# A change to a kernel

A Trainium2 kernel in raw Bass. Each change is traced through the code before it is run; then its result is given, and at the end why.

## The inputs

From the reference program:

~~~python
kernel_name = 'mk_gnn_preln_d1_gnn_r8_93fdd7'
_drawn_inputs = setup_inputs
def setup_inputs(seed: int=0):
    np.random.seed(seed)
    _w = jnp.asarray
    def _rec_inputs():
        import jax
        import jax.numpy as jnp
        _gk = jax.random.key(seed)
        x = -0.000202 + 1 * jax.random.normal(jax.random.fold_in(_gk, 1), (6250, 128), jnp.float32)
        _s = jax.random.randint(jax.random.fold_in(_gk, 2), (100000,), 0, 6250, jnp.int32)
        _d = jax.random.randint(jax.random.fold_in(_gk, 3), (100000,), 0, 6250, jnp.int32)
        _loop = jnp.arange(6250, dtype=jnp.int32)
        src = jnp.concatenate([_s, _d, _loop])
        dst = jnp.concatenate([_d, _s, _loop])
        _o = jnp.argsort(dst, stable=True)
        src = src[_o]
        dst = dst[_o]
        edge_type_3 = jax.random.randint(jax.random.fold_in(_gk, 12), (206250,), 0, 3, jnp.int32)
        node_type_3 = jax.random.randint(jax.random.fold_in(_gk, 13), (6250,), 0, 3, jnp.int32)
        return (x, src, dst, edge_type_3, node_type_3)
    x, src, dst, edge_type_3, node_type_3 = _rec_inputs()
    def _L0_gnn_setup():
        import jax, jax.numpy as jnp
        import numpy as np
        N_NODES = 6250
        N_EDGES = 100000
        D = 128
        T = 3
        NODE_IN = D + T * D
        key = jax.random.key(seed)
        ks = jax.random.split(key, 8)
        scale = 0.05
        return {'node_feature': jax.random.normal(ks[0], (N_NODES, D), jnp.float32), 'W_e': jax.random.normal(ks[1], (T, D, D), jnp.float32) * scale, 'b_e': jnp.zeros((T, D), jnp.float32), 'W_n': jax.random.normal(ks[2], (T, D, NODE_IN), jnp.float32) * scale, 'b_n': jnp.zeros((T, D), jnp.float32), 'edge_src': jax.random.randint(ks[3], (N_EDGES,), 0, N_NODES, jnp.int32), 'edge_dst': jax.random.randint(ks[4], (N_EDGES,), 0, N_NODES, jnp.int32), 'edge_type': jax.random.randint(ks[5], (N_EDGES,), 0, T, jnp.int32), 'node_type': jax.random.randint(ks[6], (N_NODES,), 0, T, jnp.int32)}
    _L0_gnn_all = _L0_gnn_setup()
    _L0_gnn_in = {k: v for k, v in _L0_gnn_all.items() if k in ('W_e', 'b_e', 'W_n', 'b_n')}
    del _L0_gnn_all
    return {'x': x, 'src': src, 'dst': dst, 'edge_type_3': edge_type_3, 'node_type_3': node_type_3, 'L0_gnn_W_e': _L0_gnn_in['W_e'], 'L0_gnn_b_e': _L0_gnn_in['b_e'], 'L0_gnn_W_n': _L0_gnn_in['W_n'], 'L0_gnn_b_n': _L0_gnn_in['b_n']}
def setup_inputs(seed=0):
    import zlib
    import numpy as np
    out = dict(_drawn_inputs(seed))
    spreads = {'L0_gnn_b_e': (0.0, 0.1), 'L0_gnn_b_n': (0.0, 0.1)}
    factors = {}
    for name, (base, spread) in spreads.items():
        noise = np.random.default_rng([zlib.crc32(name.encode()), seed]).standard_normal(out[name].shape)
        drawn = base * np.exp(spread * noise) if base else spread * noise
        out[name] = jnp.asarray(drawn.astype(out[name].dtype))
    for name, factor in factors.items():
        out[name] = (out[name] * factor).astype(out[name].dtype)
    return out
~~~

## The kernel

This version passes the check below. Parts that the changes do not touch are left out, as marked.

~~~python
import concourse.bass as bass
from concourse import mybir
from contextlib import ExitStack
F32 = mybir.dt.float32
I32 = mybir.dt.int32
BF16 = mybir.dt.bfloat16
F16 = mybir.dt.float16
I16 = mybir.dt.int16
ALU = mybir.AluOpType
ACT = mybir.ActivationFunctionType
AX_X = mybir.AxisListType.X
P = 128
T = 3
EPS = 1e-5
TPG = 4
GE = TPG * P
UN = 4
HN = 8
MN = 8
CHUNKS = (8, 24)
XB = 4
DEVIATE = (6, 23)
FAR = 1 << 20
PAD_SRC = 2666666
PAD_TYPE = -T * PAD_SRC
BATCHES = 26
BW = 2
WT = 15
WE = WT * P
LEAD = 12
SLOTS = 5
OFF = (0, 3, 9, 11)
WID = (8, 8, 7, 9)
WS = 9
MID = 9
WG = 20
D_OFF = (0, 4, 9, 13, 17, 21, 25, 29, 33, 36, 40, 44, 47, 51, 55)
D_WID = (9, 9, 7, 7, 7, 7, 6, 6, 6, 8, 8, 7, 9, 9, 9)
D_WS = 9
D_MID = 27
D_AT = (0, 7, 12)
ROUND = 12582912.0
SL = 64
CUT = (0, 10, 20, 29, 39, 47, 56, 64)
UNITS = ((0, 1), (2, 3), (4, 5, 6))
OWN = ((0, 1, 2, 3), (5, 6, 7, 8), (10, 11, 12, 13, 14))
CROSS = (4, 9)
BG = BW * len(UNITS)
HALF = 64
LEFT = 16
HB = 49
HOTS = 3
WIDE = 8
WAKE = 10
MC = 7
SLOPE = 15.5
SLACK = 64
AHEAD = 72
UNIT = 2.0 ** 24
LANE = (1.0, 16.0, 256.0)
FIELD = (0x00F, 0x0F0, 0x700)
DIGS = 4
RING_S = 6
RING_D = 6
def build(nc, x, src, dst, etype, ntype, w_e, b_e, w_n, b_n, out):
    N, D = x.shape
    E = src.shape[0]
    NB = -(-N // P)
    NF = N // P
    NR = N - NF * P
    NR16 = NR // 16 * 16
    G = -(-E // GE)
    GF = E // GE
    ER = E - GF * GE
    TD = T * D
    NW = BATCHES * BW
    E0 = E - NW * WE
    LR = LEAD + NW
    GD = -(-E0 // GE)
    NS = GD
    SF = E0 // GE
    SR = E0 - SF * GE
    PIECES = len(CUT) - 1
    NQ = T * BATCHES
    NP = D // P + T
    PW = 3 * D + 2
    BP = T * MC
    SB_ = 2
    GB = SB_ + 1
    ES = SB_ * GE
    WC = (WT + 1) // 2
    EW = ES + WC * P
    JT = HB * D_WS
    COUNT = (P, GD - P)
    assert D == P and NR and ER and GF == G - 1 and NB == MC * 7 and NB == HB
    assert SF == GD - 1 and SR and LR <= HALF and LR % 16 == 0 and BW * SL <= 128 and max(D_WID) == D_WS and WT % 2 == 1
    assert HB * max(z - a for a, z in zip(CUT, CUT[1:])) <= 512 and CUT[-1] == SL
    assert EW % 4 == 0 and OFF[-1] + WS == WG and D_OFF[-1] + D_WS == SL and JT < 2048
    assert BW * WE * LANE[-1] < UNIT and SLOPE * G * 1.0 <= N and P < GD <= 2 * P
    table = nc.dram_tensor("message_table", [NB * P, TD], F32, kind="Internal").ap()
    table_rows = table.rearrange("n (t d) -> (n t) d", t=T)
    own_hT = nc.dram_tensor("own_hT", [NB, D, P], F32, kind="Internal").ap()
    D0, D1 = 1, NS - 7
    def group_at(s):
        return NS - 1 - s
    PART = [(b, t) for t in range(T) for b in range(2)] + [(b, t) for b in range(2, BATCHES) for t in range(T)]
    Q_OF = {part: q for q, part in enumerate(PART)}
    DENSE = [("build", k) for k in range(BG)]
# ... lines 109 to 116 left out
    SPLIT = (-1, -1, -1, 0, 0, 1, 1, 2, 3, 3, 4, 5, 5, 6, 7, 7, 8, 9, 9, 10, 11)
    FIRST_USE = {Q_OF[0, m // MC] * MC + m % MC: m for m in range(BP)}
    def splits_at(s):
        return [m for m in range(BP) if SPLIT[m] == s]
    EARLY = BG
    SIZE = {"prod": 3, "finish": 9}
    BUILD_SIZE = (2, 2, 3)
    def size(piece):
        kind, i = piece
        return BUILD_SIZE[i % 3] if kind == "build" else SIZE[kind]
# ... lines 127 to 140 left out
    def reach_s(g):
        return (SLOPE * g - SLACK - MID) // P, (SLOPE * g + AHEAD + WG - 1) // P
    def reach_d(w):
        first = SLOPE / TPG * (E0 // P + w * WT)
        return (first - SLACK - D_MID) // P, (first + AHEAD + SL - 1) // P
    def touches(g, i):
        return reach_s(g)[0] <= i <= reach_s(g)[1]
    def wide_touches(w, i):
        return reach_d(w)[0] <= i <= reach_d(w)[1]
# ... lines 150 to 162 left out
    HAND = dealt([])
    for _ in range(6):
        HAND = dealt([f + 1 for f in plan(HAND)[4]])
    PROD_STEP, LAST, READY, ORDER, FIN = plan(HAND)
    def pieces(s):
        return HAND.get(s, [])
    LATE = [j for j in range(NB) if FIN[j] > LAST[NQ - 2] + 2]
    SECOND = LATE[1::2]
    def bank_last(j):
        return max([k for k in range(j) if (k in SECOND) == (j in SECOND)], default=None)
    STEPS = FIN[-1] + 3
    BLOCK_AT = {i: FIN[j] for j, i in enumerate(ORDER)}
    def gone(i, s):
        return i < 0 or i >= NB or BLOCK_AT[i] <= s - 2
    def finished(s):
        return len([f for f in FIN if f <= s - 2])
    def ring_bases():
        base, at, moves, top = int(reach_s(group_at(0))[1]) - RING_S + 1, {}, {}, int(reach_s(group_at(0))[1])
        for s in range(NS):
            low, high = (max(int(v), 0) for v in reach_s(group_at(s)))
            while gone(top, s) and top > high:
                top -= 1
            if low < base:
                new = top - RING_S + 1
                assert new <= low and new < base, (s, low, top, base)
                moves[s] = (base, new, [(i - base, i - new) for i in range(top, base - 1, -1)], (0, base - new))
                base = new
            assert high < base + RING_S
            at[s] = base
        return at, moves
    def wide_bases():
        base, at, moves, first, seen = int(reach_d(0)[0]), {}, {}, int(reach_d(0)[0]), 0
        for b in range(BATCHES):
            s = LAST[Q_OF[b, 0]] + 2
            low, high = int(reach_d(b * BW)[0]), int(reach_d(b * BW + BW - 1)[1])
            while gone(first, s) and first < low:
                first += 1
            if high >= base + RING_D:
# ... lines 201 to 207 left out
    BASE_S, MOVES_S = ring_bases()
    BASE_D, MOVES_D = wide_bases()
    assert not {0, 1} & set(MOVES_D)
    MOVED_AT = sorted([(s, "s", s) for s in MOVES_S] + [(LAST[Q_OF[b, 0]] + 2, "d", b) for b in MOVES_D])
    ADD_S, ADD_D, THROUGH, MOVED = [], [], [], {}
    n = 0
    for s in range(STEPS):
# ... lines 215 to 225 left out
        if s < NS:
            n += 1
            ADD_S.append(n)
        THROUGH.append(n)
    def places(j):
        i, step, out, wait = ORDER[j], FIN[j] + 1, [], THROUGH[READY[ORDER[j]]]
        moved = [(kind, k) for s, kind, k in MOVED_AT if s <= step]
        if any(touches(g, i) for g in range(NS)):
            out.append(("s", i - BASE_S[min(step, NS - 1)]))
        if any(wide_touches(w, i) for w in range(NW)):
            out.append(("d", i - BASE_D[max(b for b in range(BATCHES) if b == 0 or LAST[Q_OF[b, 0]] + 2 <= step)]))
        return out, max([wait] + [MOVED[m] for m in moved])
    def sums_of(s):
        return [q for q in range(NQ) if LAST[q] + 1 == s]
    def turns_of(s):
        return [q for q in range(NQ) if LAST[q] + 1 == s]
    def adds_of(s):
        return [q for q in range(NQ) if LAST[q] + 2 == s]
    def fin_at(s):
        return [j for j in range(NB) if FIN[j] == s]
    SWITCH = min(p for p in range(NQ * MC) if PROD_STEP[p] >= SPLIT[-1] + 3)
    def slot_of(p):
        return p % 2 if p < SWITCH else p % DIGS
    SLOT_USER = [max([o for o in range(max(p - 2 * DIGS, 0), p) if slot_of(o) == slot_of(p)], default=None)
                 for p in range(NQ * MC)]
    LEFT_OVER, COMING = {}, {}
# ... lines 252 to 262 left out
    CHECK = LAST[NQ - 1] + 2
    with ExitStack() as ctx:
        def sb(name, shape, dt=F32):
            return ctx.enter_context(nc.sbuf_tensor(name, shape, dt))
        def sem(name):
            return ctx.enter_context(nc.semaphore(name))
        ring_s = sb("ring_s", [P, T, LEFT + RING_S * P])
        ring_d = sb("ring_d", [P, T, RING_D * P])
        ring = {"s": ring_s[:, :, LEFT:], "d": ring_d[:, :, :]}
        mem = sb("mem", [P, T * NB * PW // 2])
        planes = mem[:, :].bitcast(BF16).rearrange("p (t h w) -> p t h w", t=T, h=NB)
        raw = mem[:, :].rearrange("p (t h w) -> p t h w", t=T, h=NB)[:, :, :, D // 2:D // 2 + D]
        def chunk(m):
            return m // MC, slice(m % MC * MC, (m % MC + 1) * MC)
# ... lines 277 to 279 left out
        def prep(a, k):
            return a[:, k * EW:(k + 1) * EW]
        def near(a):
            return a[:, 0:ES].rearrange("p (b j) -> p b j", b=SB_)
        def far(a):
            return a[:, ES:EW]
        FW = EW - ES
        SPARE_AT = EW + 4 * FW
        EDGES_AT = SPARE_AT + 7 * TD + 8 * P
# ... lines 289 to 297 left out
        AB = HB * BW * SL
        KEPT = [u for own in OWN for u in own]
        JW = HB * sum(D_WID[u] for u in KEPT)
        JAT = {u: HB * sum(D_WID[v] for v in KEPT if v < u) for u in KEPT}
        JB = max(AB, NB * D)
        arena = sb("arena", [P, JB + -(-JW // 2)])
        counts = [arena[:, a * AB // 2:(a + 1) * AB // 2].bitcast(I16).rearrange("p (h c) -> p h c", h=HB)
                  for a in range(2)]
        jhot = arena[:, JB:].bitcast(BF16)
        xb = arena[:, 0:NB * D]
        wn_raw = arena[:, NB * D:NB * D + T * NP * D].rearrange("p (t i) -> p t i", t=T)
        lhot = sb("lhot", [P, len(KEPT), P], BF16)
        jmid = {u: sb(f"jmid{u}", [P, 1, HB * D_WID[u]], BF16) for u in CROSS}
        lmid = {u: sb(f"lmid{u}", [P, 1, P], BF16) for u in CROSS}
        onehot = sb("onehot", [P, 4, TPG, T * WS])
        iota_c = sb("iota_c", [P, 1])
        iota_j = sb("iota_j", [P, HB * D_WS], F16)
        iota_l = sb("iota_l", [P, P], F16)
        ident = sb("ident", [P, P])
# ... lines 317 to 338 left out
        consts_at = 7 * TD + 6 * P
        off_v = spare[:, consts_at:consts_at + WC]
        wid_v = spare[:, consts_at + WC:consts_at + 2 * WC]
        upper = spare[:, consts_at + 2 * WC:consts_at + 2 * WC + 1]
        firsts = spare[:, consts_at + 2 * WC + 1:consts_at + 2 * WC + 4]
        fields = sb("fields", [P, DIGS * MC * P // 2])
        dig = fields[:, :].bitcast(I16).rearrange("p (s h c) -> p s h c", s=DIGS, h=MC)
        dig_f = fields[:, :].bitcast(F16).rearrange("p (s h c) -> p s h c", s=DIGS, h=MC)
        weT = fields[:, 0:TD]
        be_all = fields[:, TD:TD + TD // 2].bitcast(BF16)
        wnT = sb("wnT", [P, NP, TD])
        bn_all = sb("bn_all", [P, TD], BF16)
        ones = sb("ones", [P, P], BF16)
        pick = sb("pick", [3, 2])
        ntT = sb("ntT", [P, NB])
        mask = sb("mask", [P, T, NB])
        stats = sb("stats", [P, 4, 6])
        mv = sb("mv", [P, NB, 2])
        std = sb("std", [P, NB])
        rstd = sb("rstd", [P, NB])
        nbias = sb("nbias", [P, NB])
        eps = sb("eps", [P, 1])
        zero = sb("zero", [P, 1])
        warm = sb("warm", [P, 1])
        work = mem[:, EDGES_AT + 5 * EW:EDGES_AT + 5 * EW + 4 * TD + 12 * D]
        msg = work[:, 0:4 * TD].rearrange("p (s t) -> p s t", s=4)
        more = rows[:, SB_:SLOTS, :, :].rearrange("p s u d -> p (s u d)")
        def msg_at(i):
            s = i % MN
            return msg[:, s, :] if s < UN else more[:, (s - UN) * TD:(s - UN + 1) * TD]
        h = work[:, 4 * TD:4 * TD + 4 * D].rearrange("p (s d) -> p s d", s=4)
        hT = work[:, 4 * TD + 4 * D:4 * TD + 12 * D].rearrange("p (s d) -> p s d", s=HN)
        own = sb("own", [P, 8 * D])
        xr = own[:, 0:4 * D].rearrange("p (s d) -> p s d", s=4)
        hT_own = own[:, 4 * D:8 * D].rearrange("p (s d) -> p s d", s=4)
        rest_of = [m[:, 0:MC * D].rearrange("p (h d) -> p h d", h=MC) for m in (fields[:, MC * D:], own)]
        fb_h_own = fields[:, 0:D]
        fb_hT_own = fields[:, D:2 * D]
        slots = sb("slots", [BW * SL, 2, D])
        seen = mv[:, :, :].rearrange("p h k -> p (h k)")[:, 0:NQ]
        seen_all = sb("seen_all", [BW * SL, 1])
        seen_ok = sb("seen_ok", [1, 2])
        ps = [ctx.enter_context(nc.psum_tensor(f"ps{i}", [P, 512], F32)) for i in range(8)]
        psT = ps[0:2]
        psH = [ps[2], ps[3], ps[6], ps[7]]
        psE = ps[4:6]
        psS = ps[0]
        psI = ps[1]
        psB = ps[2:5]
        psQ = ps[5:7]
        psF = ps[7]
        def sums_bank(j):
            return psQ[(NQ - 2) % 2] if j in SECOND else psF
        edges_in = sem("edges_in")
        x_in = [sem(f"x_in{i}") for i in range(3)]
        we_in = sem("we_in")
        wn_in = sem("wn_in")
        bias_in = sem("bias_in")
        small_in = sem("small_in")
        zeroed = sem("zeroed")
        consts = sem("consts")
        windows = sem("windows")
        lead_ok = sem("lead_ok")
        ident_ok = sem("ident_ok")
        types_ok = sem("types_ok")
        bias_ok = sem("bias_ok")
        pads = sem("pads")
        xpad = sem("xpad")
        dv = sem("dv")
        w_t = sem("w_t")
        w_c = sem("w_c")
        stat = sem("stat")
        var_ok = sem("var_ok")
        std_ok = sem("std_ok")
        norm_ok = sem("norm_ok")
        idx_ok = sem("idx_ok")
        key_ok = sem("key_ok")
        jkey_ok = sem("jkey_ok")
        low_ok = sem("low_ok")
        turn_t = sem("turn_t")
        turn_a = sem("turn_a")
        turn_d = sem("turn_d")
        ok_all = sem("ok_all")
        ctl_ok = sem("ctl_ok")
        acc_zero = sem("acc_zero")
        h_ok = sem("h_ok")
        h_t = sem("h_t")
        hT_ok = sem("hT_ok")
        tab_mm = sem("tab_mm")
        tab_msg = [sem(f"tab_msg{i}") for i in range(UN)]
        tab_out = [sem(f"tab_out{i}") for i in range(MN)]
        landed = [sem(f"landed{i}") for i in range(SLOTS)]
        hot_ok = sem("hot_ok")
        grp_mm = sem("grp_mm")
        acc_add = sem("acc_add")
        m_in = [sem(f"m_in{i}") for i in range(MC)]
        m_top = sem("m_top")
        m_rest = sem("m_rest")
        m_mid = sem("m_mid")
        m_low = sem("m_low")
# ... lines 439 to 442 left out
        d_build = sem("d_build")
        d_count = sem("d_count")
        d_prod = sem("d_prod")
        d_sum = sem("d_sum")
# ... lines 447 to 477 left out
        ROWS_OUT = [16 * len(range(s, NB, MN)) for s in range(MN)]
        SETS = "AAAAAADDDADAADADA"
        IDX, LOW, KEY, PAIR, OK, TYP = 4, 6, 7, 9, 15, 16
        TURN_AT = (22, 24, 26, 28, 30, 32, 34, 36, 41, 42, 43, 44, 45, 46, 47)
        SHARED = 35
        ZEROED = [(one, t, a) for one in (ring_s, ring_d) for t in range(T) for a in range(0, one.shape[2], GE)]
        EDGE_LOADS = 3 * 6 + 4
        G16 = (SF - P) // 16 * 16
        CUTS = (0,) + CHUNKS + (NB,)
        X_PARTS = -(-(NF - CHUNKS[1]) // XB)
        def blk(i):
            return slice(i * D, (i + 1) * D)
        def act_has(i):
            return i % 2 == 0 or i < SHARED
        def wide_keys(to, m):
            n = 2 * TPG
            b = (m - PAIR) // 3
            return (to[:, :, b * n:(b + 1) * n].rearrange("p w (c h) -> p c h w", h=2),
                    psE[m % 2][:, :].rearrange("p (c h w) -> p c h w", h=2, w=HALF)[:, :, :, LEAD:LR])
        def bank_of(i, p):
            return i // 3 * PIECES + p
        def set_sem(m):
            e = SETS[m]
            return turn_a if e == "A" else turn_d, SETS[:m + 1].count(e)
        block = ctx.enter_context(nc.Block())
        @block.sync
        def _(sp):
            def load_x_rows(a, b, c):
                sp.dma_start(xb[:, a * D:b * D],
                             x[a * P:b * P, :].rearrange("(b p) d -> p b d", p=P)).then_inc(x_in[c], 16)
            arrays = ((e_src, src), (e_typ, etype), (e_dst, dst))
            def first_groups(to, e0):
                sp.dma_start(near(to)[0:P, 0, :], e0[0:P * GE]
                             .rearrange("(r j) -> r j", j=GE)).then_inc(edges_in, 16)
            def more_groups(to, e0):
                sp.dma_start(near(to)[0:G16, 1, :], e0[P * GE:(P + G16) * GE]
                             .rearrange("(r j) -> r j", j=GE)).then_inc(edges_in, 16)
            def last_groups(to, e0):
                sp.dma_start(near(to)[G16:SF - P, 1, :], e0[(P + G16) * GE:SF * GE]
                             .rearrange("(r j) -> r j", j=GE)).then_inc(edges_in, 16)
                sp.dma_start(near(to)[SF - P:GD - P, 1, 0:SR], e0[SF * GE:E0]
                             .rearrange("(r j) -> r j", r=1)).then_inc(edges_in, 16)
            def dense_tiles(e0):
                return e0[E0 - LEAD * WE:E].rearrange("(w u j) -> w u j", u=WT, j=P)
            def dense_rows(to, e0):
                here = far(to).rearrange("p (c j) -> p c j", j=P)
                for h in range(2):
                    sp.dma_start(here[h * HALF:h * HALF + LR, 0:WC - h, :],
                                 dense_tiles(e0)[:, h:WT:2, :]).then_inc(edges_in, 16)
# ... lines 527 to 558 left out
            def load_planes(m):
                if m >= MC:
                    sp.wait_ge(m_top, m - MC + 1)
                t, at = chunk(m)
                sp.dma_start(raw[:, t, at, :], table[at.start * P:at.stop * P, t * D:(t + 1) * D]
                             .rearrange("(h p) d -> p h d", p=P)).then_inc(m_in[m % MC], 16)
            def load_x(j):
                i = ORDER[j]
                if j >= 4:
                    sp.wait_ge(o_st[j % 4], 16 * (j // 4))
                n = min(P, N - i * P)
                sp.dma_start(xr[0:n, j % 4, :], x[i * P:i * P + n, :]).then_inc(x_ld[j % 4], 16)
                sp.dma_start(hT_own[:, j % 4, :], own_hT[i, :, :]).then_inc(hT_ld[j % 4], 16)
            def store(j):
                i = ORDER[j]
                sp.wait_ge(fin_ok, j + 1)
                n = min(P, N - i * P)
                sp.dma_start(out[i * P:i * P + n, :], xr[0:n, j % 4, :]).then_inc(o_st[j % 4], 16)
# ... lines 577 to 590 left out
        def _(pool):
# ... lines 592 to 602 left out
            pool.iota(bound[:, SB_:GB], [[0, 1]], base=E0 // P - LEAD * WT, channel_multiplier=WT,
                      allow_small_or_imprecise_dtypes=True).then_inc(consts, 1)
            pool.iota(iota_j[:, :], [[1, HB * D_WS]], base=1, channel_multiplier=0,
                      allow_small_or_imprecise_dtypes=True).then_inc(consts, 1)
            pool.iota(iota_l[:, :], [[1, P]], base=1, channel_multiplier=0,
# ... lines 608 to 646 left out
        def _(pe):
            n = [0]
            def weight(a):
                if n[0] >= 2:
                    pe.wait_ge(w_c, n[0] - 1)
                pe.transpose(psT[n[0] % 2][:, 0:P], a, ident[:, :]).then_inc(w_t, 1)
                n[0] += 1
            pe.wait_ge(consts, 6)
            for k in range(WAKE):
                pe.matmul(psE[k % 2][:, 0:HB * WIDE], iota_l[:, :], iota_j[:, 0:HB * WIDE], start=True, stop=True)
            pe.wait_ge(ident_ok, 1)
            pe.wait_ge(we_in, 16)
            for t in range(T):
                weight(we_raw[:, t, :])
            def tr(i):
                pe.wait_ge(h_ok, i + 1)
                pe.transpose(psT[i % 2][:, 0:P], h[:, i % UN, :], ident[:, :]).then_inc(h_t, 1)
            def mm(i):
# ... lines 665 to 675 left out
                pe.matmul(psH[s][:, 0:TD], hT[:, i % HN, :], weT[:, :], start=False, stop=True).then_inc(tab_mm, 1)
            def turn(m, n, cols):
                if m >= 2:
                    pe.wait_ge(*set_sem(m - 2))
                for u in range(n):
                    t = pe.transpose(psE[m % 2][:, u * P:(u + 1) * P], cols(u), ident[:, :])
                t.then_inc(turn_t, 1)
            def row(m, n, col):
                pe.wait_ge(*set_sem(m - 2))
                for b in range(n):
                    t = pe.matmul(psE[m % 2][0:1, b * P:(b + 1) * P], col(b), ident[:, :], start=True, stop=True)
                t.then_inc(turn_t, 1)
            def part(u):
                return slice(u * P, (u + 1) * P)
            pe.wait_ge(w_c, n[0])
            tr(0)
            for i in range(NB):
                if i + 1 < NB:
                    tr(i + 1)
                mm(i)
                if i in TURN_AT:
                    m = TURN_AT.index(i)
                    if m < IDX:
                        if m == 0:
                            pe.wait_ge(wn_in, 16)
                        turn(m, T, lambda t: wn_raw[:, t, m * D:(m + 1) * D])
                    elif m < LOW:
                        if m == IDX:
                            pe.wait_ge(idx_ok, 1)
                        turn(m, TPG, lambda u: e_idx[:, m - IDX, part(u)])
                    elif m < KEY:
                        pe.wait_ge(low_ok, 1)
                        row(m, GB, lambda b: lo[:, b:b + 1])
                    elif m < PAIR:
                        if m == KEY:
                            pe.wait_ge(key_ok, 1)
                        turn(m, TPG, lambda u: near(e_key)[:, m - KEY, part(u)])
                    else:
                        if m == PAIR:
                            pe.wait_ge(jkey_ok, 1)
                        b, a = divmod(m - PAIR, 3)
                        turn(m, TPG, lambda u: e_jlo[:, a, part(TPG * b + u)])
            pe.wait_ge(ok_all, 1)
            row(OK, 1, lambda b: all_ok[:, 0:1])
            pe.wait_ge(types_ok, 1)
            turn(TYP, 1, lambda t: nt_f)
            for k in range(UN):
                pe.wait_ge(tab_msg[k], len(range(k, NB, UN)))
            pe.wait_ge(*set_sem(OK))
            pe.wait_ge(*set_sem(TYP))
            def gathered(s):
                pe.wait_ge(landed[s % SLOTS], 16 * TPG * (s // SLOTS + 1))
                pe.wait_ge(hot_ok, s + 1)
                if s >= 1:
                    pe.wait_ge(acc_add, ADD_S[s - 1])
                to = psS[:, 0:T * WG].rearrange("p (t w) -> p t w", t=T)
                for u in range(TPG):
                    m = pe.matmul(to[:, :, OFF[u]:OFF[u] + WS], rows[:, s % SLOTS, u, :],
                                  onehot[:, s % 4, u, :].rearrange("p (t w) -> p t w", t=T),
                                  start=(u == 0), stop=(u == TPG - 1), skip_group_check=True)
                m.then_inc(grp_mm, 1)
            def hots(i, u):
                if u in CROSS:
                    return lmid[u][:, 0, :], jmid[u][:, 0, :]
                return lhot[:, KEPT.index(u), :], jhot[:, JAT[u]:JAT[u] + HB * D_WID[u]]
            def count(i):
                pe.wait_ge(dhot_ok, i + 1)
                for p in UNITS[i % 3]:
                    m = bank_of(i, p)
                    if m >= 3:
                        pe.wait_ge(d_count, m - 2)
                    low, high = CUT[p], CUT[p + 1]
                    tiles = [u for u in range(WT) if D_OFF[u] < high and D_OFF[u] + D_WID[u] > low]
                    for u in tiles:
                        a, z = max(D_OFF[u], low), min(D_OFF[u] + D_WID[u], high)
                        rows_hot, cols_hot = hots(i, u)
                        t = pe.matmul(psB[m % 3][:, HB * (a - low):HB * (z - low)], rows_hot,
                                      cols_hot[:, HB * (a - D_OFF[u]):HB * (z - D_OFF[u])],
                                      start=(u == tiles[0]), stop=(u == tiles[-1]), skip_group_check=True)
                    t.then_inc(d_build, 1)
            def product(i):
                q, c = divmod(i, MC)
                t = PART[q][1]
                if c == 0 and q >= 2:
                    pe.wait_ge(acc_add, ADD_D[q - 2])
                if i in FIRST_USE:
                    pe.wait_ge(m_low, FIRST_USE[i] + 1)
                pe.wait_ge(dig_ok, i + 1)
                for e in range(MC):
                    m = pe.matmul(psQ[q % 2][0:BW * SL, 0:3 * D + 1], dig_f[:, slot_of(i), e, :],
                                  planes[:, t, c * MC + e, 0:3 * D + 1], start=(c + e == 0),
                                  stop=(c == MC - 1 and e == MC - 1))
                m.then_inc(d_prod, 1)
            def turn_slots(q):
                pe.wait_ge(d_sum, q + 1)
                pe.transpose(psQ[q % 2][:, 3 * D:3 * D + BW * SL], slots[:, q % 2, :],
                             ident[0:BW * SL, 0:BW * SL]).then_inc(d_turn, 1)
            def finish(j):
                pe.wait_ge(hT_ld[j % 4], 16 * (j // 4 + 1))
                to = sums_bank(j)
                if bank_last(j) is not None:
                    pe.wait_ge(fin_ok, bank_last(j) + 1)
                if j in SECOND:
                    pe.wait_ge(acc_add, ADD_D[NQ - 2])
                pe.matmul(to[:, 0:TD], ones[:, :], bn_all[:, :], start=True, stop=False)
                pe.matmul(to[:, 0:TD], hT_own[:, j % 4, :], wnT[:, 0, :], start=False, stop=False)
                held, count = places(j)
                pe.wait_ge(acc_add, count)
                for k, (kind, at) in enumerate(held):
                    for t in range(T):
                        m = pe.matmul(to[:, 0:TD], ring[kind][:, t, at * P:(at + 1) * P], wnT[:, 1 + t, :],
                                      start=False, stop=(k == len(held) - 1 and t == T - 1))
                m.then_inc(fin_mm, 1)
            for kind, i in DENSE[0:EARLY]:
                count(i)
            for s in range(STEPS):
                if s < NS:
                    gathered(s)
                for j in fin_at(s - 1):
                    finish(j)
                for kind, i in pieces(s)[:2]:
                    if kind == "build":
                        count(i)
                    else:
                        product(i)
# ... lines 801 to 807 left out
                if s == CHECK + 1:
                    pe.wait_ge(d_count, BATCHES * BW * PIECES)
                    pe.wait_ge(seen_in, 1)
                    pe.matmul(psB[0][0:1, 0:P], seen_all[:, 0:1], ident[:, :], start=True, stop=True).then_inc(seen_t, 1)
            pe.wait_ge(ctl_ok, 1)
            rest = pe.value_load(flag[0:1, 0:1], min_val=0, max_val=1)
            with pe.If(rest > 0):
                turns = pe.alloc_register("turns")
                pe.reg_mov(turns, 16 * TPG)
                with pe.Fori(0, G) as r:
                    pe.wait_ge(fb_land, pe.snap(turns, min_val=1))
                    pe.reg_add(turns, turns, 16 * TPG)
                    with pe.Fori(0, NB) as k:
                        pe.wait_ge(fb_hot, r * NB + (k + 1))
                        for u in range(TPG):
                            m = pe.matmul(psS[:, 0:TD], rows[:, 0, u, :], fb_one[:, u, :],
                                          start=(u == 0), stop=(u == TPG - 1))
                        m.then_inc(fb_mm, 1)
# ... lines 826 to 836 left out
        def _(act):
# ... lines 838 to 844 left out
            def weight(o, a):
                act.wait_ge(w_t, n[0] + 1)
                act.copy(o, psT[n[0] % 2][:, 0:a]).then_inc(w_c, 1)
                n[0] += 1
            def deviations(c):
                a, b = CUTS[c], CUTS[c + 1]
                act.wait_ge(var_ok, c + 1)
                act.activation(std[:, a:b], mv[:, a:b, 1], ACT.Sqrt, bias=eps[:, 0:1]).then_inc(std_ok, 1)
            def norm(i):
                act.activation(h[:, i % UN, :], xb[:, blk(i)], ACT.Relu, scale=rstd[:, i:i + 1],
                               bias=nbias[:, i:i + 1]).then_inc(h_ok, 1)
            def copy_t(i):
                act.wait_ge(h_t, i + 1)
                if i >= HN:
                    act.wait_ge(tab_mm, i - HN + 1)
                    act.wait_ge(hT_out[i % HN], 16 * (i // HN))
                act.copy(hT[:, i % HN, :], psT[i % 2][:, 0:P]).then_inc(hT_ok, 1)
            def relu(i):
                act.wait_ge(tab_mm, i + 1)
                if i >= MN:
                    act.wait_ge(tab_out[i % MN], 16 * (i // MN))
                act.activation(msg_at(i), psH[i % UN][:, 0:TD], ACT.Relu).then_inc(tab_msg[i % UN], 1)
            def take(m):
                act.wait_ge(turn_t, m + 1)
                if m < IDX:
                    act.copy(wnT[:, m, :], psE[m % 2][:, 0:TD]).then_inc(turn_a, 1)
                    return
                if m < LOW:
                    b = m - IDX
                    act.copy(idx[:, b * P:b * P + COUNT[b], :].rearrange("p g u -> p u g"),
                             psE[m % 2][:, :].rearrange("p (u g) -> p u g", u=TPG)[:, :, 0:COUNT[b]]).then_inc(turn_a, 1)
                    return
                act.copy(*wide_keys(wkey if (m - PAIR) % 3 else jkey, m)).then_inc(turn_a, 1)
            act.wait_ge(zeroed, 2)
            act.activation(warm[:, :], eps[:, 0:1], ACT.Sqrt, bias=zero[:, 0:1])
            deviations(0)
            for t in range(T):
                weight(weT[:, t * D:(t + 1) * D], P)
            act.wait_ge(norm_ok, 1)
            norm(0)
            for i in range(NB):
                if i + 1 < NB:
                    if i + 1 in DEVIATE:
                        deviations(DEVIATE.index(i + 1) + 1)
                    if i + 1 in CHUNKS:
                        act.wait_ge(norm_ok, CHUNKS.index(i + 1) + 2)
                    norm(i + 1)
                copy_t(i)
                if i >= 1 and act_has(i - 1):
                    relu(i - 1)
                if i - 1 in TURN_AT and SETS[TURN_AT.index(i - 1)] == "A":
                    take(TURN_AT.index(i - 1))
            relu(NB - 1)
            act.wait_ge(turn_t, TYP + 1)
            act.copy(ntT[:, :], psE[TYP % 2][:, 0:NB]).then_inc(turn_a, 1)
            def counted(i):
                q, k = divmod(i, BG)
                if k == 0 and q >= 2:
                    act.wait_ge(dig_ok, (Q_OF[q - 2, T - 1] + 1) * MC)
                for p in UNITS[i % 3]:
                    m, n = bank_of(i, p), CUT[p + 1] - CUT[p]
                    a = k // 3 * SL + CUT[p]
                    act.wait_ge(d_build, m + 1)
                    act.copy(counts[q % 2][:, :, a:a + n],
                             psB[m % 3][:, 0:HB * n].rearrange("p (w h) -> p h w", w=n)).then_inc(d_count, 1)
            def plane_top(m):
                t, at = chunk(m)
                act.wait_ge(m_in[m % MC], 16 * (m // MC + 1))
                act.copy(planes[:, t, at, 0:D], raw[:, t, at, :]).then_inc(m_top, 1)
            def plane_mid(m):
                t, at = chunk(m)
                act.wait_ge(m_rest, m + 1)
                act.copy(planes[:, t, at, D:2 * D], rest_of[m % 2]).then_inc(m_mid, 1)
            for i in range(3):
                counted(i)
            plane_top(0)
            counted(3)
            plane_top(1)
            plane_mid(0)
            plane_top(2)
            counted(4)
            plane_mid(1)
            counted(5)
            plane_mid(2)
            act.wait_ge(turn_d, SETS[:OK + 1].count("D"))
            for s in range(STEPS):
                if s > 0:
                    for m in splits_at(s - 1):
                        plane_mid(m)
                for kind, i in pieces(s):
                    if kind == "build":
                        counted(i)
                for m in splits_at(s):
                    plane_top(m)
            act.wait_ge(ctl_ok, 1)
            rest = act.value_load(flag[0:1, 0:1], min_val=0, max_val=1)
            with act.If(rest > 0):
                act.wait_ge(d_prod, NQ * MC)
                for a in range(4):
                    act.wait_ge(o_st[a], 16 * len(range(a, NB, 4)))
                edges = (src, etype, dst)
                with act.Fori(0, GF) as r:
                    act.wait_ge(fb_free, r + 1)
                    for a in range(3):
                        act.dma_start(fb_raw[:, a, :].unsqueeze(1), edges[a][0:GF * GE].rearrange("(g p u) -> p g u", u=TPG, p=P)
                                      [:, bass.ds(r, 1), :]).then_inc(fb_in, 16)
                act.wait_ge(fb_free, GF + 2)
                for a in range(3):
                    m = ER // TPG
                    act.dma_start(fb_raw[0:m, a, :], edges[a][GF * GE:GF * GE + m * TPG]
                                  .rearrange("(p u) -> p u", u=TPG)).then_inc(fb_in, 16)
                    act.dma_start(fb_raw[m:m + 1, a, 0:ER % TPG], edges[a][GF * GE + m * TPG:E]
                                  .rearrange("(p u) -> p u", p=1)).then_inc(fb_in, 16)
                act.wait_ge(fb_add, G * NB)
                def again(i, n, at):
                    act.wait_ge(fb_row, i + 1)
                    act.dma_start(xr[0:n, 0, :], x[at, :]).then_inc(fb_x, 16)
                    act.wait_ge(fb_x, i * 16 + 16)
                    act.activation(fb_h_own, xr[:, 0, :], ACT.Relu, scale=rstd[:, bass.ds(i, 1)],
                                   bias=nbias[:, bass.ds(i, 1)]).then_inc(fb_h, 1)
                    act.copy(fb_stage[:, :, :], nodes[:, :, bass.ds(i * P, P)])
                    act.wait_ge(fb_t, i + 1)
                    act.copy(fb_hT_own, psF[:, TD:TD + P]).then_inc(fb_hT, 1)
                    act.wait_ge(fb_row, i + 2)
                    act.dma_start(out[at, :], xr[0:n, 0, :]).then_inc(fb_out, 16)
                    act.wait_ge(fb_out, i * 16 + 16)
# ... lines 971 to 974 left out
        def _(dve):
            c = [0]
            def link(ins):
                c[0] += 1
                ins.then_inc(dv, 1)
                dve.wait_ge(dv, c[0])
# ... lines 981 to 1002 left out
            link(dve.tensor_tensor(bound[:, SB_:GB], bound[:, SB_:GB], upper[:, :], ALU.subtract))
            def three_rows(b, to):
                part, top = bias_p, bias_h
                left = bias[b]
                for k in range(2):
                    link(dve.tensor_copy(top[:, k, :], left))
                    link(dve.scalar_tensor_tensor(out=part[:, k, :], in0=top[:, k, :], scalar=pick[:, k:k + 1], in1=left,
                                                  op0=ALU.mult, op1=ALU.add))
                    left = part[:, k, :]
                return dve.tensor_copy(to, left)
            def sums(i):
                dve.bn_stats(stats[:, i % 4, :], xb[:, blk(i)]).then_inc(stat, 1)
            def moments(i):
                dve.wait_ge(stat, i + 1)
                return dve.bn_aggr(mv[:, i, :], stats[:, i % 4, :])
            def chunk_stats(a, b, whole=True):
                sums(a)
                for i in range(a, b):
                    if i + 1 < b:
                        sums(i + 1)
                    m = moments(i)
                if whole:
                    m.then_inc(var_ok, 1)
            def inverses(k):
                a, b = CUTS[k], CUTS[k + 1]
                dve.wait_ge(std_ok, k + 1)
                link(dve.reciprocal(rstd[:, a:b], std[:, a:b]))
                dve.scalar_tensor_tensor(out=nbias[:, a:b], in0=mv[:, a:b, 0], scalar=-1.0, in1=rstd[:, a:b],
                                         op0=ALU.mult, op1=ALU.mult).then_inc(norm_ok, 1)
            def relu(i):
                dve.wait_ge(tab_mm, i + 1)
                if i >= MN:
                    dve.wait_ge(tab_out[i % MN], 16 * (i // MN))
                dve.tensor_scalar(msg_at(i), psH[i % UN][:, 0:TD], 0.0, None, ALU.max).then_inc(tab_msg[i % UN], 1)
# ... lines 1037 to 1044 left out
            def parts(a, u):
                return near(a)[:, :, u * P:(u + 1) * P]
            def tile(a, u):
                return far(a)[:, u * P:(u + 1) * P]
            def level(a):
                return a[:, 0:SB_].unsqueeze(2)
# ... lines 1051 to 1080 left out
            def unsigned(a):
                return a.bitcast(mybir.dt.uint32)
# ... lines 1083 to 1098 left out
            dve.tensor_scalar(e_jlo[:, 2, :].bitcast(I32), far(e_typ), 2.0 ** 25, 127 * 2.0 ** 23, ALU.mult, ALU.add)
            link(dve.scalar_tensor_tensor(out=e_jlo[:, 0, :], in0=far(e_rel), scalar=float(HB), in1=e_hi,
                                          op0=ALU.mult, op1=ALU.add))
            link(dve.scalar_tensor_tensor(out=e_jlo[:, 0, :], in0=e_jlo[:, 0, :], scalar=1.0,
# ... lines 1103 to 1108 left out
            def hot(s):
                if s >= 4:
                    dve.wait_ge(grp_mm, s - 3)
                dve.tensor_tensor(onehot[:, s % 4, :, :], iota_b, key[:, group_at(s), :].unsqueeze(2).to_broadcast(shape),
                                  ALU.is_equal).then_inc(hot_ok, 1)
            def dense_hot(i):
                b, k = divmod(i, BG)
                w, kind = b * BW + k // 3, k % 3
                if i >= 3:
                    o = i - 3 if kind == 2 else i - 2
                    dve.wait_ge(d_build, bank_of(o, UNITS[o % 3][-1]) + 1)
                def column_hot(to, u):
                    dve.tensor_scalar(to, iota_j[:, 0:HB * D_WID[u]], jkey[:, w, u:u + 1], wkey[:, w, u:u + 1],
                                      ALU.is_equal, ALU.mult)
                numbers = iota_l[:, :] if i < 2 else iota_n
                for u in OWN[kind]:
                    column_hot(jhot[:, JAT[u]:JAT[u] + HB * D_WID[u]], u)
                if kind < 2:
                    u = CROSS[kind]
# ... lines 1128 to 1133 left out
                dve.tensor_tensor(lhot[:, at:at + n, :], numbers.unsqueeze(1).to_broadcast(full),
                                  lkey[:, w, u:u + n].unsqueeze(2).to_broadcast(full),
                                  ALU.is_equal).then_inc(dhot_ok, 1)
            def taken(m, to, n):
                dve.wait_ge(turn_t, m + 1)
                return to.rearrange("p g u -> p u g"), psE[m % 2][:, :].rearrange("p (u g) -> p u g", u=TPG)[:, :, 0:n]
            def take_low():
                dve.wait_ge(turn_t, LOW + 1)
                got = psE[LOW % 2]
                for base in sorted(set(BASE_S.values())):
                    here = [group_at(s) for s in range(NS) if BASE_S[s] == base]
                    m = dve.tensor_scalar(col_s[:, min(here):max(here) + 1], got[0:1, min(here):max(here) + 1],
                                          float(LEFT - P * base), 0.0, ALU.add, ALU.max)
                wide = got[0:1, SB_ * P + LEAD:SB_ * P + LR].rearrange("p (b k) -> p b k", k=BW)
                for base in sorted(set(BASE_D.values())):
# ... lines 1149 to 1152 left out
                dve.wait_ge(turn_d, 1)
                dve.tensor_scalar(col_s[:, 0:GD], col_s[:, 0:GD], float(LEFT + RING_S * P - WG), None, ALU.min)
                link(dve.tensor_scalar(col_d[:, :, 0:BW], col_d[:, :, 0:BW], float(RING_D * P - SL), None, ALU.min))
            def take_key(b):
                dve.tensor_copy(*taken(KEY + b, key[:, b * P:b * P + COUNT[b], :], COUNT[b])).then_inc(turn_d, 1)
            def take_low_bits(b):
                m = PAIR + 3 * b + 1
                dve.wait_ge(turn_t, m + 1)
                to, got = wide_keys(lkey, m)
                dve.tensor_scalar(to, got, 1.0, None, ALU.add).then_inc(turn_d, 1)
            relu(SHARED)
            take_low()
# ... lines 1165 to 1170 left out
            link(dve.tensor_reduce(all_ok[:, :], e_ok, AX_X, ALU.min))
            dve.sem_inc(ok_all, 1)
            relu(SHARED + 8)
            take_low_bits(0)
            dve.wait_ge(turn_a, 1)
            own_w = wnT[:, 0, :].rearrange("p (t o) -> p t o", t=T)
            dve.tensor_tensor(own_w, own_w, ident[:, :].unsqueeze(1).to_broadcast([P, T, D]), ALU.add)
            dve.wait_ge(small_in, 32)
            dve.tensor_copy(nt_f, nt_raw).then_inc(types_ok, 1)
            relu(SHARED + 10)
            dve.wait_ge(turn_a, SETS[:PAIR + 3].count("A"))
            dve.wait_ge(turn_d, SETS[:PAIR + 2].count("D"))
            dense_hot(0)
            relu(SHARED + 12)
            take_low_bits(1)
            dve.wait_ge(turn_a, SETS[:PAIR + 6].count("A"))
            dve.wait_ge(turn_d, SETS[:PAIR + 5].count("D"))
            dense_hot(1)
            assert SHARED + 12 == NB - 2
            dve.wait_ge(turn_t, OK + 1)
            link(dve.tensor_reduce(rest_row[:, :], psE[OK % 2][0:1, 0:P], AX_X, ALU.min))
            dve.sem_inc(turn_d, 1)
            cols = [dve.alloc_register(f"col{k}") for k in range(4)]
            dense_cols = [dve.alloc_register(f"dense_col{k}") for k in range(4)]
            def at_col(reg, width, most):
                return bass.ds(dve.snap(reg, min_val=0, max_val=most), width)
            def add_to(there, sums_, count):
                if count > 1:
                    dve.wait_ge(acc_add, count - 1)
                dve.tensor_tensor(there, sums_, there, ALU.add).then_inc(acc_add, 1)
            def add_scaled(there, sums_, scale, count):
                if count > 1:
                    dve.wait_ge(acc_add, count - 1)
                dve.scalar_tensor_tensor(out=there, in0=sums_, scalar=scale, in1=there,
                                         op0=ALU.mult, op1=ALU.add).then_inc(acc_add, 1)
            def shift(one, move, step, count):
                steps_, (a, n) = move[2], move[3]
                dve.wait_ge(fin_mm, finished(step))
                for k, (was, now) in enumerate(steps_):
                    dve.wait_ge(acc_add, count - len(steps_) - 1 + k)
                    dve.tensor_copy(one[:, :, now * P:(now + 1) * P], one[:, :, was * P:(was + 1) * P]).then_inc(acc_add, 1)
                dve.wait_ge(acc_add, count - 1)
                dve.memset(one[:, :, a * P:(a + n) * P], 0.0).then_inc(acc_add, 1)
            def add(s):
                g = group_at(s)
                if s == 0 or g % 4 == 3:
                    dve.load(cols, col_s[0:1, g - g % 4:g - g % 4 + 4])
                dve.wait_ge(grp_mm, s + 1)
                add_to(ring_s[:, :, at_col(cols[g % 4], WG, LEFT + RING_S * P - WG)], psS[:, 0:T * WG].rearrange("p (t w) -> p t w", t=T), ADD_S[s])
            def dense_add(q):
                b, t = PART[q]
                if t == 0 or b < 2:
                    if t == 0 and b in MOVES_D:
                        shift(ring["d"], MOVES_D[b], LAST[q] + 2, MOVED["d", b])
                    dve.load(dense_cols, col_d[0:1, b, :])
                dve.wait_ge(d_turn, q + 1)
                for k in range(BW):
                    add_scaled(ring_d[:, t, at_col(dense_cols[k], SL, RING_D * P - SL)],
                               psQ[q % 2][:, 3 * D + k * SL:3 * D + (k + 1) * SL], UNIT / LANE[t], ADD_D[q] - BW + k + 1)
            def digits(p):
                q, c = divmod(p, MC)
                b, t = PART[q]
                if t == 0 and c == 0:
                    dve.wait_ge(d_count, BW * PIECES * (b + 1))
                if SLOT_USER[p] is not None:
                    dve.wait_ge(d_prod, SLOT_USER[p] + 1)
                if p == SWITCH:
                    dve.wait_ge(m_low, BP)
                dve.tensor_scalar(dig[:, slot_of(p), :, :], counts[b % 2][:, c * MC:(c + 1) * MC, :], FIELD[t], None,
                                  ALU.bitwise_and).then_inc(dig_ok, 1)
            def all_seen():
                dve.wait_ge(d_sum, NQ)
                link(dve.tensor_reduce(seen_all[:, :], seen[:, :], AX_X, ALU.add))
                dve.sem_inc(seen_in, 1)
            def judge():
                dve.wait_ge(seen_t, 1)
                link(dve.tensor_reduce(seen_ok[:, 0:1], psB[0][0:1, 0:P], AX_X, ALU.add))
                link(dve.scalar_tensor_tensor(out=seen_ok[:, 1:2], in0=seen_ok[:, 0:1], scalar=float(NW * WE),
                                              in1=rest_row[:, :], op0=ALU.is_equal, op1=ALU.mult))
                dve.tensor_scalar(flag[:, 0:1], seen_ok[:, 1:2], -1.0, 1.0, ALU.mult, ALU.add).then_inc(ctl_ok, 1)
            def dense_sum(q):
                dve.wait_ge(d_prod, (q + 1) * MC)
                if q >= 2:
                    dve.wait_ge(d_turn, q - 1)
                dve.tensor_scalar(seen[:, q:q + 1], psQ[q % 2][0:BW * SL, 3 * D:3 * D + 1], UNIT / LANE[PART[q][1]], None, ALU.mult)
                dve.tensor_reduce(slots[:, q % 2, :], psQ[q % 2][0:BW * SL, 0:3 * D].rearrange("p (v d) -> p d v", v=3),
                                  AX_X, ALU.add).then_inc(d_sum, 1)
            def plane_rest(m):
                t, at = chunk(m)
                dve.wait_ge(m_top, m + 1)
                if m >= 2:
                    dve.wait_ge(m_low, m - 1)
                dve.tensor_tensor(rest_of[m % 2], raw[:, t, at, :], planes[:, t, at, 0:D], ALU.subtract).then_inc(m_rest, 1)
            def plane_low(m):
                t, at = chunk(m)
                dve.wait_ge(m_mid, m + 1)
                dve.tensor_tensor(planes[:, t, at, 2 * D:3 * D], rest_of[m % 2], planes[:, t, at, D:2 * D],
                                  ALU.subtract).then_inc(m_low, 1)
            def finish(j):
                i = ORDER[j]
                dve.wait_ge(x_ld[j % 4], 16 * (j // 4 + 1))
                dve.wait_ge(fin_mm, j + 1)
                for t in range(T):
                    if t:
                        dve.wait_ge(fin_part, (T - 1) * j + t)
                    dve.scalar_tensor_tensor(out=xr[:, j % 4, :], in0=sums_bank(j)[:, t * D:(t + 1) * D], scalar=mask[:, t, i:i + 1],
                                             in1=xr[:, j % 4, :], op0=ALU.mult, op1=ALU.add).then_inc(
                                                 fin_part if t < T - 1 else fin_ok, 1)
# ... lines 1279 to 1332 left out
            with dve.If(rest > 0):
# ... lines 1334 to 1337 left out
                def rest_group(r):
# ... lines 1339 to 1347 left out
                    with dve.Fori(0, NB) as k:
# ... lines 1349 to 1353 left out
                        there = nodes[:, :, bass.ds(k * P, P)]
                        dve.tensor_tensor(there, psS[:, 0:TD].rearrange("p (n t) -> p t n", t=T), there,
                                          ALU.add).then_inc(fb_add, 1)
                        dve.wait_ge(fb_add, r * NB + (k + 1))
# ... lines 1358 to 1379 left out
_INS = ["x", "src", "dst", "edge_type_3", "node_type_3", "L0_gnn_W_e", "L0_gnn_b_e", "L0_gnn_W_n", "L0_gnn_b_n"]
def kernel(**inputs):
# ... lines 1382 to 1387 left out
    for name in _INS:
        a = _np.ascontiguousarray(inputs[name])
        arrays[f"in_{name}_dram"] = a
        args.append(nc.dram_tensor(f"in_{name}_dram", a.shape, _mybir.dt.from_np(a.dtype), kind="ExternalInput").ap())
    shape = _np.shape(inputs["x"])
    out = nc.dram_tensor("out_dram", shape, _mybir.dt.float32, kind="ExternalOutput").ap()
# ... lines 1394 to 1397 left out
~~~

## The check

Each version is built for the chip and then run in the instruction-level simulator with its race detector on. The run must end, and the outputs must be finite and agree with the reference within bounds. A version can fail by a data race, a semaphore race, a deadlock, NaN or inf, wrong values, a read of memory that it has not written, or a refusal by the build. The simulator fills memory that was never written with NaN and refuses most reads of bytes that still belong to an earlier tile. The race detector takes semaphore waits and drains, with what follows from them, as order. Queue order serves between TensorE's matmuls and transposes, except in the row-tile case below; on another engine it does not order a compute instruction's write after an earlier compute instruction's read, whatever the distance. It also counts as data races, when nothing orders them, two engines on one PSUM bank and 32-partition quadrant, reads included; two matmuls from different row tiles of one tiling mode into one bank and quadrant; and two Pool instructions in which different Q7 cores both read or both write the same 16 partitions, the cores being counted from each operand's start partition. A wait on an engine's compute instruction covers its earlier compute instructions. Most reads of SBUF or PSUM bytes last written under another tensor's name are refused, padding included.

## Change 1, to the kernel above

~~~diff
--- before.py
+++ after.py
@@ -387,6 +387,8 @@
         psB = ps[2:5]
         psQ = ps[5:7]
         psF = ps[7]
+        def group_sums(s):
+            return psS[:, s % 2 * P:s % 2 * P + T * WG].rearrange("p (t w) -> p t w", t=T)
         def sums_bank(j):
             return psQ[(NQ - 2) % 2] if j in SECOND else psF
         edges_in = sem("edges_in")
@@ -726,9 +728,9 @@
             def gathered(s):
                 pe.wait_ge(landed[s % SLOTS], 16 * TPG * (s // SLOTS + 1))
                 pe.wait_ge(hot_ok, s + 1)
-                if s >= 1:
-                    pe.wait_ge(acc_add, ADD_S[s - 1])
-                to = psS[:, 0:T * WG].rearrange("p (t w) -> p t w", t=T)
+                if s >= 2:
+                    pe.wait_ge(acc_add, ADD_S[s - 2])
+                to = group_sums(s)
                 for u in range(TPG):
                     m = pe.matmul(to[:, :, OFF[u]:OFF[u] + WS], rows[:, s % SLOTS, u, :],
                                   onehot[:, s % 4, u, :].rearrange("p (t w) -> p t w", t=T),
@@ -1216,7 +1218,7 @@
                 if s == 0 or g % 4 == 3:
                     dve.load(cols, col_s[0:1, g - g % 4:g - g % 4 + 4])
                 dve.wait_ge(grp_mm, s + 1)
-                add_to(ring_s[:, :, at_col(cols[g % 4], WG, LEFT + RING_S * P - WG)], psS[:, 0:T * WG].rearrange("p (t w) -> p t w", t=T), ADD_S[s])
+                add_to(ring_s[:, :, at_col(cols[g % 4], WG, LEFT + RING_S * P - WG)], group_sums(s), ADD_S[s])
             def dense_add(q):
                 b, t = PART[q]
                 if t == 0 or b < 2:
~~~

### Trace

1. The diff, hunk by hunk.
   - Hunk 1 adds `group_sums(s)`, a view of `psS` (which is `ps[0]`) at columns `s % 2 * P` to `s % 2 * P + 60`, since T*WG = 3*20 = 60.
   - Hunk 2, on PE in `gathered(s)`: the wait `acc_add >= ADD_S[s - 1]` for s >= 1 becomes `acc_add >= ADD_S[s - 2]` for s >= 2, and the destination becomes `group_sums(s)`.
   - Hunk 3, on DVE in `add(s)`: the PSUM operand becomes `group_sums(s)`.

2. Shapes and bounds. Even s uses columns 0..59 and odd s uses 128..187, fp32. A bank holds 512 fp32, so both halves lie in the single 2 KiB bank of `ps[0]`. The slice `s % 2 * P:s % 2 * P + T * WG` parses as (s%2)*128, so it is 0:60 or 128:188. The rearrange yields [128, 3, 20], as before. The operand is legal for PE output and for a DVE read, with one PSUM input on DVE.

3. Are the written columns still covered? The matmuls use OFF = (0, 3, 9, 11) and WS = 9, so the windows are 0..8, 3..11, 9..17 and 11..19: all 20 columns per type. In each half, u=0 has `start=True`, which clears the bits of the whole bank over all four quadrants (the output has 128 partitions). Later matmuls of the group then overwrite where the bit is clear and add where it is set. The groups s and s+1 are issued whole, four matmuls in a row on PE, so group s is complete before the start of s+1 clears its bits. The Trainium skill's PSUM page states that the clear touches bits, not data, so group s's sums remain readable. Values therefore survive, provided ordering holds.

4. Ordering on PE and DVE, first trips. s=0: no acc_add wait; the four matmuls write 0..59 and raise `grp_mm` to 1. DVE `add(0)` waits `grp_mm >= 1` and reads columns 0..59 of `ps[0]`, raising `acc_add` to ADD_S[0]. s=1 on PE: waits `landed[1] >= 64` and `hot_ok >= 2`, and no acc_add wait. It writes columns 128..187 of `ps[0]`, same bank and all four quadrants. Is anything else holding these matmuls behind the read in `add(0)`?

5. Candidates for such an order at s=1. `hot_ok >= 2` comes from DVE `hot(1)`; if `hot(1)` is issued after `add(0)`, a wait on it covers DVE's earlier instructions. The DVE step loop is in left-out lines (1279 to 1332). `hot(s)` waits `grp_mm >= s - 3`, and `onehot` has four slots, so the hots are built to run ahead of the adds: with slot depth 4, `hot(s)` needs only group s-4 finished. If `hot(s+1)` directly followed `add(s)`, the removed PE wait on `ADD_S[s - 1]` would have been redundant and four slots pointless. The placement of the DVE calls cannot be read.

6. Other PE waits between groups. After `gathered(0)`, PE runs `finish` for `fin_at(-1)`, none, then up to two `pieces(0)`: `count(i)` waits `dhot_ok` and `d_count`, `product(i)` waits `dig_ok`, perhaps `m_low` and, for `c == 0` and `q >= 2`, `acc_add` at `ADD_D[q - 2]`. `dhot_ok` and `dig_ok` come from DVE, and might in some step sit after an `add`; pieces of step s belong to the same step's work, and nothing printed makes every step contain one tied to `add(s)`. `finish(j)` waits `acc_add` on `places(j)`, covering older blocks only. In steps without such work, PE moves from `gathered(s)` to `gathered(s+1)` on `landed` and `hot_ok` alone.

7. Middle trip, s=50. PE waits `acc_add >= ADD_S[48]`; this orders `add(48)`, which read the same half 0..59, before the rewrite. So the same bytes are safe. The read of `add(49)` at columns 128..187 is ordered after `grp_mm >= 50`, while `gathered(50)` writes columns 0..59 of the same bank without waiting for ADD_S[49]. Different addresses, one bank, all quadrants. The Trainium skill's PSUM page says that disjoint columns of one bank × quadrant still collide, TensorE write against VectorE read included, with no arbitration.

8. Could the semaphores or a hang go wrong? Increment counts are unchanged: `grp_mm` one per group, `acc_add` per add. The relaxed wait is weaker than the old, so it adds no cycle. The last trip, s = NS-1, waits ADD_S[NS-3], which is reached.

9. Earlier tenants of columns 128..187: `psT[0]` is `ps[0]` and its transposes write only columns 0..127, so the odd half is fresh; the matmul with start writes it before the read. The wait on `tab_msg` follows the transpose copies. The fallback uses `psS[:, 0:TD]` after `ctl_ok`, later than all groups.

10. Weighing. Values, bounds, counts and initial bytes close. What stays open is the bank: PE writing one half of `ps[0]` while DVE reads the other, with the ordering wait removed. Only a `hot(s+1)` placed after `add(s)` at every s would close it, which the four-deep `onehot` ring speaks against. The forecast is a data race, as a PSUM bank conflict in the first steps.

Verdict before the run: it fails with a data race (chance of passing: 10 in 100).

### Result

The version failed with a data race.

~~~text
PsumBankConflict: PSUM bank conflict (core 0): DVE READ(ps0) and the earlier PE WRITE(ps0) both use PSUM bank 0, partitions 0-31, and nothing orders them: the earlier instruction is PE instruction #273 and engine DVE is only synchronized with PE instructions through #269.
Prior Instruction I-3845 :  PE Matmult out=[dt.float32@ps0_set+139:[[512, 128], [20, 3], [1, 9]]] in=[dt.float32@onehot_set+189:[[432, 128], [1, 27]], dt.float32@rows_set+896:[[2560, 128], [1, 128]]] start_tensor_calc=False stop_tensor_calc=True tile_size=(128, 128) tile_position=(0, 0)  update:S[grp_mm]++1
Current Instruction I-13838 : DVE TensorTensor out=[dt.float32@ring_s_set:R[DVE_tmp_13841][[2352, 128], [784, 3], [1, 20]]] in=[dt.float32@ps0_set:[[512, 128], [1, 60]], dt.float32@ring_s_set:R[DVE_tmp_13841][[2352, 128], [784, 3], [1, 20]]] op=AluOpType.add  update:S[acc_add]++1
~~~

## Trying a fix

Steps 4, 7 and 10 found this fault. PE #273 is `gathered(1)`'s last matmul, at `ps0_set+139` = 128 + OFF[3]. The DVE TensorTensor is `add(0)`, reading columns 0..59, ordered only through #269, the last matmul of `gathered(0)`. Alternate groups need separate banks.

~~~diff
--- before.py
+++ after.py
@@ -389,5 +389,5 @@
         psF = ps[7]
         def group_sums(s):
-            return psS[:, s % 2 * P:s % 2 * P + T * WG].rearrange("p (t w) -> p t w", t=T)
+            return (psS, psI)[s % 2][:, 0:T * WG].rearrange("p (t w) -> p t w", t=T)
         def sums_bank(j):
             return psQ[(NQ - 2) % 2] if j in SECOND else psF
~~~

Odd groups move to `psI`, so a group and its successor use different banks. The wait on `ADD_S[s - 2]` orders the last read of a bank before its rewrite. Its earlier tenant `psT[1]` is finished once the table messages are waited for, and no PSUM is added. The main risk is a left-out use of `psI` during the steps; its name suggests the fallback, likely after `ctl_ok`. A hidden reliance on the stricter wait is a smaller risk. Chance of passing: 87 in 100.

The patched version failed with a data race.

~~~text
PsumBankConflict: PSUM bank conflict (core 0): DVE READ(ps1) and the earlier PE WRITE(ps1) both use PSUM bank 1, partitions 0-31, and nothing orders them: the earlier instruction is PE instruction #273 and engine DVE is only synchronized with PE instructions through #265. Two engines may not access one 2048-byte PSUM bank within the same 32-partition quadrant at the same time, reads included and whether or not their bytes overlap (here partitions 0-127 on PE and 0-127 on DVE): the bank is one single-ported RAM per partition and the hardware does not arbitrate. On trn2 the NEFF runs to completion and NRT reports TRAINIUM_NC_ERROR_TYPE_PSUM_COLLISION (NRT_EXEC_COMPLETED_WITH_ERR, code 1004), a colliding read can return corrupted data and a colliding Activation or DVE write is mostly dropped; measured for every pairing of a PE write, an Activation read or write and a DVE read or write in one block, clean across quadrants and across banks. Order the two with a semaphore wait, or put them on different banks. (neuron-cc's scheduler fences such pairs, in a pass concourse does not run; Tile 
~~~

### A second try, on top of the first

The first cause holds and its fault is gone from this message, but the patch fell short: it gave odd groups a bank still in use. PE #273 is again `gathered(1)`'s last matmul, now in `ps1`. A DVE instruction reads `ps1` while ordered only through #265, the last instruction before `gathered(0)`'s #266 to #269, so it is no `add`. Likely `psI` holds the iota behind `iota_b` or `iota_n`, whose definitions are left out. No other bank is idle: `psB` serves the counts, `psQ` the products, `psF` the finishes. This repair frees one. The six early builds fill banks 0 to 13 and may keep the rotation of three; from m = 14 two suffice, each waiting for `d_count >= m - 1`. `psB[2]` then serves odd groups, once `gathered(1)` has waited for the early copies.

~~~diff
--- before.py
+++ after.py
@@ -389,5 +389,8 @@
         psF = ps[7]
         def group_sums(s):
-            return (psS, psI)[s % 2][:, 0:T * WG].rearrange("p (t w) -> p t w", t=T)
+            return (psS, psB[2])[s % 2][:, 0:T * WG].rearrange("p (t w) -> p t w", t=T)
+        EARLY_BANKS = EARLY // 3 * PIECES
+        def count_bank(m):
+            return psB[m % 3 if m < EARLY_BANKS else m % 2]
         def sums_bank(j):
             return psQ[(NQ - 2) % 2] if j in SECOND else psF
@@ -729,4 +732,6 @@
                 pe.wait_ge(landed[s % SLOTS], 16 * TPG * (s // SLOTS + 1))
                 pe.wait_ge(hot_ok, s + 1)
+                if s == 1:
+                    pe.wait_ge(d_count, EARLY_BANKS)
                 if s >= 2:
                     pe.wait_ge(acc_add, ADD_S[s - 2])
@@ -746,5 +751,5 @@
                     m = bank_of(i, p)
                     if m >= 3:
-                        pe.wait_ge(d_count, m - 2)
+                        pe.wait_ge(d_count, m - 2 if m < EARLY_BANKS else m - 1)
                     low, high = CUT[p], CUT[p + 1]
                     tiles = [u for u in range(WT) if D_OFF[u] < high and D_OFF[u] + D_WID[u] > low]
@@ -752,5 +757,5 @@
                         a, z = max(D_OFF[u], low), min(D_OFF[u] + D_WID[u], high)
                         rows_hot, cols_hot = hots(i, u)
-                        t = pe.matmul(psB[m % 3][:, HB * (a - low):HB * (z - low)], rows_hot,
+                        t = pe.matmul(count_bank(m)[:, HB * (a - low):HB * (z - low)], rows_hot,
                                       cols_hot[:, HB * (a - D_OFF[u]):HB * (z - D_OFF[u])],
                                       start=(u == tiles[0]), stop=(u == tiles[-1]), skip_group_check=True)
@@ -909,5 +914,5 @@
                     act.wait_ge(d_build, m + 1)
                     act.copy(counts[q % 2][:, :, a:a + n],
-                             psB[m % 3][:, 0:HB * n].rearrange("p (w h) -> p h w", w=n)).then_inc(d_count, 1)
+                             count_bank(m)[:, 0:HB * n].rearrange("p (w h) -> p h w", w=n)).then_inc(d_count, 1)
             def plane_top(m):
                 t, at = chunk(m)
~~~

From `gathered(1)` on, `psB[2]` belongs to odd groups alone, and `psI` is left as it was. At the change of rotation m = 14 follows bank 12 in `psB[0]` and m = 15 follows 13 in `psB[1]`, both covered by the new count. The main risk is a deadlock: the third piece of a build now needs its first copied, and ACT may first wait in `plane_mid` for DVE, whose order is left out. A hidden use of `psB[2]` is possible but unlikely. Chance of passing: 77 in 100.

The patched version passed the check.

The run confirms that `psB[2]` can serve odd groups; the patched version was not run on a chip. The patch cures the fault and keeps the relaxed `ADD_S[s - 2]` wait. It gives up the third count bank from m = 14. Its `s == 1` wait asks for 14 copies, where `psB[2]`'s last early count, m = 11, needs 12. No run tested a hunk alone. That `psI` holds the iota is a guess at left-out lines.

## Why change 1 failed

The rule comes from the messages and the Trainium skill's PSUM page: two engines may not use one PSUM bank and 32-partition quadrant unordered, even at disjoint columns. Before the change, the PE wait on `ADD_S[s - 1]` protected the single buffer. A bank given to odd groups must also hold nothing that is still needed in the columns that they write, and every other engine's use of it must be ordered against theirs. A chip would be harmed when the accesses overlap: the page reports status 1004 and wrong data in the read.

The trace in hindsight. The forecast was right. Step 7 decided it: same bank, different columns, with only `ADD_S[s - 2]` awaited. One sentence of step 6 says too much: for s >= 1, `gathered(s+1)` does not go on `landed` and `hot_ok` alone but also waits for `acc_add` at `ADD_S[s - 1]`. That wait does not cover `add(s)`, so the conclusion stands. Steps 5 and 6 rested on left-out lines: the placement of the DVE calls, `dealt` and `plan`. The result settles the doubt left there: no `hot` or other wait put the next group after the `add` in the reported pair.

To carry over. When a PSUM buffer is split in two and the producer's wait is relaxed by one turn, check that the halves lie in different banks, or at least different quadrants: disjoint columns of one bank still conflict between TensorE writes and VectorE reads. Check too that the second bank holds nothing still needed in the columns written and that its other users are ordered before or after, as the `s == 1` wait does for the early counts in `psB[2]`.
